# A change to a kernel

A Trainium2 kernel in Tile for eight cores. Each change is traced through the code before it is run; then its result is given, and at the end why.

## The inputs

From the reference program:

~~~python
kernel_name = 'mk_perceiver_d1_seqx_r8_81eca4'
~~~

The reference program's inputs, by name, type and shape, before any split over the cores:

~~~text
x: bfloat16 [1, 64, 128]
ctx_768: bfloat16 [1, 6272, 96]
L0_xattn_Wq: bfloat16 [128, 1024]
L0_xattn_Wk: bfloat16 [96, 1024]
L0_xattn_Wv: bfloat16 [96, 1024]
L0_xattn_Wout: bfloat16 [1024, 128]
L0_xattn_bout: bfloat16 [128]
L0_attn_Wq: bfloat16 [128, 128]
L0_attn_Wk: bfloat16 [128, 128]
L0_attn_Wv: bfloat16 [128, 128]
L0_attn_Wo: bfloat16 [128, 128]
L0_attn_qn_w: bfloat16 [8]
L0_attn_kn_w: bfloat16 [8]
L0_ffn_Wg: bfloat16 [128, 8]
L0_ffn_W1: bfloat16 [8, 128, 512]
L0_ffn_b1: bfloat16 [8, 512]
L0_ffn_W2: bfloat16 [8, 512, 128]
L0_ffn_b2: bfloat16 [8, 128]
L0_ffn_Ws1: bfloat16 [128, 512]
L0_ffn_bs1: bfloat16 [512]
L0_ffn_Ws2: bfloat16 [512, 128]
L0_ffn_bs2: bfloat16 [128]
~~~

## The kernel

This version passes the check below.

~~~python
import numpy as np
import concourse.bass as bass
from concourse import mybir
ALL = ("core_a", "core_b", "hbm")
BF = mybir.dt.bfloat16
F32 = mybir.dt.float32
ACT = mybir.ActivationFunctionType
ALU = mybir.AluOpType
AX = mybir.AxisListType
G = [list(range(8))]
NT, KP = 7, 112
QS = 1.5 * 128.0 ** -0.5
QMAX, CMAX, SHIFT = 3.2, 42.0, 60.0
EPS32 = float(np.finfo(np.float32).eps)
def input_shard_spec():
    return {
        "ctx_768": (None, ALL, None),
        "L0_xattn_Wq": (None, ALL),
        "L0_xattn_Wk": (None, ALL),
        "L0_xattn_Wv": (None, ALL),
        "L0_xattn_Wout": (ALL, None),
        "L0_attn_Wq": (ALL, None),
        "L0_attn_Wk": (ALL, None),
        "L0_attn_Wv": (ALL, None),
        "L0_ffn_W1": (ALL, None, None),
        "L0_ffn_b1": (ALL, None),
        "L0_ffn_W2": (ALL, None, None),
        "L0_ffn_b2": (ALL, None),
        "L0_ffn_Ws1": (None, ALL),
        "L0_ffn_bs1": (ALL,),
        "L0_ffn_Ws2": (ALL, None),
    }
def kernel(tc, ins, outs):
    nc = tc.nc
    out = outs[0]
    w = ins
    pid = nc.sync.partition_id()
    E = mybir.EngineType
    with (
        tc.sbuf_pool(name="wts", bufs=1) as wp,
        tc.sbuf_pool(name="act", bufs=1) as ap,
        tc.psum_pool(name="res", bufs=1) as resp,
        tc.psum_pool(name="misc", bufs=2) as mp,
        tc.manual_schedule(engines={E.PE, E.DVE, E.Activation, E.SP}),
    ):
        V, S, PE = nc.vector, nc.scalar, nc.tensor
        x_sb = wp.tile([64, 128], BF, name="x_sb")
        ctxa = wp.tile([KP, NT, 98], BF, name="ctxa")
        wq = wp.tile([128, 128], BF, name="wq")
        wk = wp.tile([96, 128], BF, name="wk")
        wqkv = wp.tile([48, 128], BF, name="wqkv")
        w8 = wp.tile([128, 2, 8], BF, name="w8")
        wv = wp.tile([96, 128], BF, name="wv")
        wout = wp.tile([128, 128], BF, name="wout")
        wo = wp.tile([128, 128], BF, name="wo")
        bout = wp.tile([1, 128], BF, name="bout")
        w1 = wp.tile([128, 576], BF, name="w1")
        brow = wp.tile([5, 128], BF, name="brow")
        wg = wp.tile([128, 9], BF, name="wg")
        w2 = wp.tile([128, 4, 128], BF, name="w2")
        ws2 = wp.tile([128, 128], BF, name="ws2")
        rows = wp.tile([2, 128], BF, name="rows")
        ld = nc.sync.dma_start
        warm = wp.tile([128, 512], BF, name="warm")
        V.memset(warm[:], 0.0)
        one256 = wp.tile([1, 256], BF, name="one256")
        V.memset(one256[:], 1.0)
        V.memset(ctxa[:, :, 96:97], 1.0)
        ld(out=x_sb[:], in_=w["x"][0])
        S.dma_start(out=wq[:], in_=w["L0_xattn_Wq"][:, :])
        ld(out=wk[:], in_=w["L0_xattn_Wk"][:, :])
        S.dma_start(out=ctxa[:, :, 0:96], in_=w["ctx_768"][0].rearrange("(p t) c -> p t c", t=NT))
        ld(out=wqkv[0:16, :], in_=w["L0_attn_Wk"][:, :])
        ld(out=wqkv[16:32, :], in_=w["L0_attn_Wq"][:, :])
        ld(out=wqkv[32:48, :], in_=w["L0_attn_Wv"][:, :])
        ld(out=wv[:], in_=w["L0_xattn_Wv"][:, :])
        ld(out=wout[:], in_=w["L0_xattn_Wout"][:, :])
        ld(out=bout[:], in_=w["L0_xattn_bout"][:].unsqueeze(0))
        for i, nm in enumerate(("L0_attn_qn_w", "L0_attn_kn_w")):
            ld(out=w8[:, i, :], in_=w[nm][:].unsqueeze(0).broadcast_to((128, 8)))
        ld(out=wo[:], in_=w["L0_attn_Wo"][:, :])
        ld(out=w1[:, 0:512], in_=w["L0_ffn_W1"][0])
        ld(out=w1[:, 512:576], in_=w["L0_ffn_Ws1"][:, :])
        ld(out=wg[:, 0:8], in_=w["L0_ffn_Wg"][:, :])
        ld(out=wg[:, 8:9], in_=w["L0_ffn_Wg"][:, bass.ds(pid, 1)])
        ld(out=w2[:], in_=w["L0_ffn_W2"][0].rearrange("(c p) h -> p c h", p=128))
        ld(out=ws2[0:64, :], in_=w["L0_ffn_Ws2"][:, :])
        ident = wp.tile([128, 128], BF, name="ident")
        nc.gpsimd.memset(ident[:], 0.0)
        nc.gpsimd.affine_select(out=ident[:], in_=ident[:], compare_op=ALU.not_equal, fill=1.0, base=0,
                                pattern=[[-1, 128]], channel_multiplier=1)
        i64 = ident[0:64, 0:64]
        cmat = wp.tile([128, 128], BF, name="cmat")
        nc.gpsimd.memset(cmat[:], -1.0 / 128)
        nc.gpsimd.affine_select(out=cmat[:], in_=cmat[:], compare_op=ALU.not_equal, fill=127.0 / 128, base=0,
                                pattern=[[-1, 128]], channel_multiplier=1)
        epst = wp.tile([128, 1], F32, name="epst")
        V.memset(epst[:], 1e-5)
        tl = ap.tile([1, 1], F32, name="tl")
        qk_all = ap.tile([98, 8, 64], BF, name="qk_all")
        qk_all_s = ap.tile([96, 8, 64], BF, name="qk_all_s")
        ones = wp.tile([128, 128], BF, name="ones")
        nc.gpsimd.memset(ones[:], 1.0)
        nc.gpsimd.memset(qk_all[96:98], -1e30)
        nc.gpsimd.memset(qk_all[96:97], -SHIFT)
        tiny = wp.tile([1, 97], BF, name="tiny")
        nc.gpsimd.memset(tiny[:], 0.0)
        nc.gpsimd.memset(tiny[:, 96:97], 1e-30)
        wvo = wp.tile([97, 129], BF, name="wvo")
        nc.gpsimd.memset(wvo[:], 0.0)
        nc.gpsimd.memset(wvo[96:97, 128:129], 1.0)
        wt = wp.tile([128, 96], BF, name="wt")
        nc.gpsimd.memset(wt[:], 0.0)
        we = wp.tile([128, 8], F32, name="we")
        top = wp.tile([128, 8], F32, name="top")
        nc.gpsimd.memset(top[:], 1e-9)
        nc.gpsimd.memset(top[:, 0:2], 1.0 + 1e-9)
        vmask = wp.tile([128, 16], BF, name="vmask")
        nc.gpsimd.memset(vmask[:], 0.0)
        nc.gpsimd.memset(vmask[0:64, 0:8], 1.0)
        nc.gpsimd.memset(vmask[64:128, 8:16], 1.0)
        orow = wp.tile([1, 128], BF, name="orow")
        nc.gpsimd.memset(orow[:], 1.0)
        sel2 = wp.tile([2, 2, 2, 64], BF, name="sel2")
        nc.gpsimd.memset(sel2[:], 0.0)
        for i, v in enumerate((2.0, 0.25)):
            nc.gpsimd.affine_select(out=sel2[:, i], in_=sel2[:, i], compare_op=ALU.not_equal, fill=v, base=0,
                                    pattern=[[-1, 2], [0, 64]], channel_multiplier=1)
        sel2f = sel2[:].rearrange("p i h t -> p i (h t)")
        w1c = wp.tile([128, 640], BF, name="w1c")
        nc.gpsimd.memset(w1c[:, 576:640], 0.0)
        wgc = wp.tile([128, 9], BF, name="wgc")
        nc.gpsimd.memset(brow[:], 0.0)
        nc.gpsimd.memset(ws2[64:128, :], 0.0)
        sel5 = wp.tile([5, 5, 64], BF, name="sel5")
        nc.gpsimd.memset(sel5[:], 0.0)
        nc.gpsimd.affine_select(out=sel5[:], in_=sel5[:], compare_op=ALU.not_equal, fill=1.0, base=0,
                                pattern=[[-1, 5], [0, 64]], channel_multiplier=1)
        ld(out=brow[0:4, :], in_=w["L0_ffn_b1"][0].rearrange("(c f) -> c f", c=4))
        ld(out=brow[4:5, 0:64], in_=w["L0_ffn_bs1"][:].unsqueeze(0))
        ld(out=rows[:, 0:64], in_=w["L0_ffn_b2"][0].rearrange("(h f) -> h f", h=2))
        ld(out=rows[:, 64:128], in_=w["L0_ffn_bs2"][:].rearrange("(h f) -> h f", h=2))
        def mtile(shape, nm, dt=F32):
            return mp.tile(shape, dt, name=nm, tag="m")
        def transpose(in_, nm):
            p = in_.shape[0]
            ps = mtile([in_.shape[1], p], nm + "tp", BF)
            PE.transpose(ps[:], in_, ident[0:p, 0:p])
            return ps
        def dummy(ps, n, width, fresh):
            for _ in range(n):
                PE.matmul(ps, warm[:, 0:128], warm[:, 0:width], start=fresh, stop=fresh, skip_group_check=True)
        rbank = resp.tile([128, 512], F32, name="rbank")
        resid = rbank[:, 0:128]
        warm_up = lambda n, width=128, fresh=True: dummy(rbank[:, 128 : 128 + width], n, width, fresh)
        def halves(dsts, lhsT, rhs, stop=False):
            for h in range(2):
                PE.matmul(dsts[h], lhsT, rhs[:, 64 * h : 64 * h + 64], start=False, stop=stop,
                          skip_group_check=True)
        def landing(nm):
            return [
                ap.tile([97, 8, 64], BF, name="O_all" + nm),
                ap.tile([64, 8, 128], BF, name="part_all" + nm),
                ap.tile([128, 65], BF, name="oT_all" + nm),
                ap.tile([128, 8, 64], BF, name="ye_all" + nm),
            ]
        fast_bufs, safe_bufs = landing(""), landing("_s")
        mx_all = ap.tile([128, 8, 4], F32, name="mx_all")
        with tc.collective(
            replica_groups=G, shared_outs=[t[:] for t in (qk_all, qk_all_s, mx_all, *fast_bufs, *safe_bufs)], sems=11
        ) as cc:
            s0, s0s, sm, *sems = cc.sems
            fast_sems, safe_sems = sems[:4], sems[4:]
            dummy(rbank[:], 4, 512, True)
            xtp = transpose(x_sb[:], "x")
            st = ap.tile([64, 6], F32, name="l1st")
            V.bn_stats(st[:], x_sb[:])
            xT = ap.tile([128, 64], BF, name="xT")
            V.tensor_copy(xT[:], xtp[:])
            warm_up(3)
            xcp = mtile([128, 64], "xcp")
            PE.matmul(xcp[:], cmat[:], xT[:], start=True, stop=True)
            mv1 = ap.tile([64, 2], F32, name="l1mv")
            V.bn_aggr(mv1[:], st[:])
            xcT = ap.tile([128, 64], BF, name="xcT")
            V.tensor_copy(xcT[:], xcp[:])
            sd1 = ap.tile([64, 1], F32, name="l1sd")
            S.activation(sd1[:], mv1[:, 1:2], ACT.Sqrt, bias=epst[0:64, :])
            wktp = transpose(wk[:], "wk")
            wkT = wp.tile([128, 96], BF, name="wkT")
            S.copy(wkT[:], wktp[:])
            warm_up(2)
            qps = mtile([128, 64], "qps")
            PE.matmul(qps[:], wq[:], xcT[:], start=True, stop=True)
            qT = ap.tile([128, 64], BF, name="qT")
            V.tensor_copy(qT[:], qps[:])
            rs1 = ap.tile([64, 1], F32, name="l1rs")
            V.reciprocal(rs1[:], sd1[:])
            diag = ap.tile([64, 64], BF, name="diag")
            V.tensor_scalar(diag[:], i64, rs1[:], QS, ALU.mult, ALU.mult)
            thr = ap.tile([64, 1], F32, name="thr")
            V.tensor_scalar(thr[:], mv1[:, 1:2], 1e-5, (QMAX / QS) ** 2, ALU.add, ALU.mult)
            warm_up(4)
            ups = mtile([64, 96], "ups")
            PE.matmul(ups[:], qT[:], wkT[:], start=True, stop=True)
            usq = ap.tile([64, 96], F32, name="usq")
            n2 = ap.tile([64, 1], F32, name="n2")
            S.activation(usq[:], ups[:], ACT.Square, accum_out=n2[:])
            u = ap.tile([64, 96], BF, name="u")
            S.copy(u[:], ups[:])
            diagg = ap.tile([64, 64], BF, name="diagg")
            V.scalar_tensor_tensor(diagg[:], n2[:].broadcast_to((64, 64)), thr[:], diag[:], ALU.is_le, ALU.mult)
            csq = ap.tile([KP, NT, 96], BF, name="csq")
            c2 = ap.tile([KP, 2], F32, name="c2")
            V.scalar_tensor_tensor(csq[:, 0:4, :], ctxa[:, 0:4, 0:96], 1.0, ctxa[:, 0:4, 0:96], ALU.mult, ALU.mult, accum_out=c2[:, 0:1])
            S.activation(csq[:, 4:7, :], ctxa[:, 4:7, 0:96], ACT.Square, accum_out=c2[:, 1:2])
            V.tensor_scalar(ctxa[:, :, 97:98], c2[:, 0:1].unsqueeze(1).broadcast_to((KP, NT, 1)), c2[:, 1:2], CMAX * CMAX, ALU.add, ALU.is_gt)
            warm_up(7)
            kps = mtile([96, 64], "kps")
            PE.matmul(kps[:], u[:], diagg[:], start=True, stop=True)
            qkT = ap.tile([96, 64], BF, name="qkT")
            S.copy(qkT[:], kps[:])
            inc = cc.remote_dma_broadcast_einops(qk_all[0:96], qkT[:], remote_sem=s0, repeat="R p f -> S p R f")
            ctxT = wp.tile([98, NT, KP], BF, name="ctxT")
            ps = mtile([98, NT, KP], "ctxtp", BF)
            for t in range(NT):
                PE.transpose(ps[:, t, :], ctxa[:, t, :], ident[0:KP, 0:KP])
            V.tensor_copy(ctxT[:, 0:2], ps[:, 0:2])
            V.tensor_copy(ctxT[:, 2:7], ps[:, 2:7])
            wvtp = transpose(wv[:], "wv")
            wvT = wp.tile([128, 96], BF, name="wvT")
            V.tensor_copy(wvT[:], wvtp[:])
            warm_up(7)
            cc.wait_inc(s0, inc, acquire=[qk_all[0:96]])
            def run(safe):
                if safe:
                    O_all, part_all, oT_all, ye_all = safe_bufs
                    s1, s2, s3, s4 = safe_sems
                    dm = lambda n, **kw: None
                    kps = mtile([96, 64], "kps")
                    PE.matmul(kps[:], u[:], diag[:], start=True, stop=True)
                    qkT = ap.tile([96, 64], BF, name="qkT_s")
                    V.tensor_copy(qkT[:], kps[:])
                    inc = cc.remote_dma_broadcast_einops(qk_all_s[:], qkT[:], remote_sem=s0s, repeat="R p f -> S p R f")
                    cc.wait_inc(s0s, inc, acquire=[qk_all_s[:]])
                    qk2 = qk_all_s[:].rearrange("p a b -> p (a b)")
                    cT = ctxT[0:96]
                else:
                    O_all, part_all, oT_all, ye_all = fast_bufs
                    s1, s2, s3, s4 = fast_sems
                    dm = warm_up
                    qk2 = qk_all[:].rearrange("p a b -> p (a b)")
                    cT = ctxT[:]
                with tc.psum_pool(name="pa", bufs=1) as pa:
                    opsA = pa.tile([97, 256], F32, name="opsA")
                    opsB = rbank[0:97, 0:256]
                    Ps = []
                    groups = ((0,), (1, 2), (3, 4), (5,), (6,))
                    def scores(g):
                        n = len(groups[g])
                        spt = pa.tile([128, 2, 512], F32, name="sp", tag="sp", bufs=2)
                        sp = spt[0:KP]
                        for i, t in enumerate(groups[g]):
                            PE.matmul(sp[:, i, :], cT[:, t, :], qk2, start=True, stop=not safe)
                            if safe:
                                PE.matmul(sp[:, i, :], ones[:, 0:KP], nmd[:].rearrange("p a b -> p (a b)"), start=False, stop=True)
                        P = ap.tile([KP, 2, 512], BF, name="P", tag="P", bufs=5)
                        S.activation(P[:, 0:n, :], sp[:, 0:n, :], ACT.Exp)
                        Ps.append(P)
                    def pv(g):
                        for i, t in enumerate(groups[g]):
                            PE.matmul(opsA[:], ctxa[:, t, 0:97], Ps[g][:, i, 0:256], start=False, stop=(t == NT - 1))
                            PE.matmul(opsB, ctxa[:, t, 0:97], Ps[g][:, i, 256:512], start=False, stop=(t == NT - 1))
                    if safe:
                        mx = ap.tile([128, 4], F32, name="mx")
                        kT = cT.rearrange("p t k -> p (t k)")
                        for b in range(4):
                            sq4 = pa.tile([128, 2, 512], F32, name="sp", tag="sp", bufs=2)
                            for i in range(2):
                                PE.matmul(sq4[:, i, 0:392], qk2[:, 128 * b : 128 * b + 128], kT[:, 392 * i : 392 * i + 392],
                                          start=True, stop=True)
                            V.tensor_reduce(mx[:, b : b + 1], sq4[:, :, 0:392], AX.XY, ALU.max)
                        inc = cc.remote_dma_broadcast_einops(mx_all[:], mx[:], remote_sem=sm, repeat="R p f -> S p R f")
                        cc.wait_inc(sm, inc, acquire=[mx_all[:]])
                        mxg = ap.tile([128, 4], F32, name="mxg")
                        V.tensor_reduce(mxg[:], mx_all[:].rearrange("p r f -> p f r"), AX.X, ALU.max)
                        nmd = ap.tile([128, 4, 128], BF, name="nmd")
                        for b in range(4):
                            V.tensor_scalar(nmd[:, b, :], ident[:], mxg[:, b : b + 1], -1.0, ALU.mult, ALU.mult)
                    scores(0)
                    scores(1)
                    for o in (opsA[:], opsB):
                        PE.matmul(o, tiny[:], one256[:], start=True, stop=False)
                    scores(2)
                    pv(0)
                    if not safe:
                        ps = mtile([128, 512], "w1cps")
                        PE.matmul(ps[:], cmat[:], w1[:, 0:512], start=True, stop=True)
                        V.tensor_copy(w1c[:, 0:512], ps[:])
                    scores(3)
                    pv(1)
                    scores(4)
                    pv(2)
                    pv(3)
                    wsum = wp.tile([48, 2], F32, name="wsum")
                    V.tensor_reduce(wsum[:, 0:1], wqkv[:], AX.X, ALU.add)
                    V.tensor_scalar(wsum[:, 1:2], wsum[:, 0:1], 1.0 / 128, None, ALU.mult)
                    wqkvc = wp.tile([48, 128], BF, name="wqkvc")
                    V.tensor_scalar(wqkvc[:], wqkv[:], wsum[:, 1:2], None, ALU.subtract)
                    wqs = wp.tile([128, 8], F32, name="wqs")
                    V.scalar_tensor_tensor(wqs[:], w8[:, 0, :], 8.0 ** -0.5, w8[:, 1, :], ALU.mult, ALU.mult)
                    pv(4)
                    O_sb = ap.tile([97, 512], BF, name="O_sb")
                    V.tensor_copy(O_sb[:, 0:256], opsA[:])
                    S.copy(O_sb[:, 256:512], opsB)
                    S.activation(tl[:], epst[0:1, :], ACT.Sqrt)
                inc = cc.remote_dma_broadcast_einops(O_all[:], O_sb[:], remote_sem=s1, rearrange="R p (S q) -> S p R q")
                with tc.psum_pool(name="pb", bufs=1) as pb:
                    wvb = mtile([128, 256], "wvops")
                    ps = wvb[0:96, 0:128]
                    PE.matmul(ps, wvT[:], wout[:], start=True, stop=True)
                    if not safe:
                        wgb = mtile([128, 73], "wgcps")
                        PE.matmul(wgb[:, 0:64], cmat[:], w1[:, 512:576], start=True, stop=True)
                        PE.matmul(wgb[:, 64:73], cmat[:], wg[:], start=True, stop=True)
                        dummy(wvb[:, 128:256], 3, 128, False)
                    dm(4)
                    V.tensor_copy(wvo[0:96, 0:128], ps)
                    x1T = pb.tile([128, 64], F32, name="x1T", tag="t1")
                    PE.matmul(x1T[:], x_sb[:], i64, start=True, stop=False, skip_group_check=True)
                    PE.matmul(x1T[:], bout[:], orow[:, 0:64], start=False, stop=False, skip_group_check=True)
                    id2 = wp.tile([64, 2, 64], BF, name="id2")
                    V.tensor_copy(id2[:], i64.unsqueeze(1).broadcast_to((64, 2, 64)))
                    id2f = id2[:].rearrange("p a b -> p (a b)")
                    if not safe:
                        V.tensor_copy(w1c[:, 512:576], wgb[:, 0:64])
                        V.tensor_copy(wgc[:], wgb[:, 64:73])
                    wqp = transpose(wqkvc[:], "wqkv")
                    V.tensor_copy(wt[:, 0:48], wqp[:])
                    V.tensor_copy(wt[:, 48:56], wqp[:, 0:8])
                    V.tensor_copy(wt[:, 72:80], wqp[:, 8:16])
                    V.tensor_tensor(wt[:, 80:96].rearrange("p (h d) -> p h d", h=2), wqp[:, 16:32].rearrange("p (h d) -> p h d", h=2),
                                    wqs[:].unsqueeze(1).broadcast_to((128, 2, 8)), ALU.mult)
                    PE.matmul(resid, id2f, x_sb[:], start=True, stop=False, skip_group_check=True)
                    PE.matmul(resid, orow[:, 0:128], bout[:], start=False, stop=False, skip_group_check=True)
                    pps = mtile([64, 129], "pps")
                    cc.wait_inc(s1, inc, acquire=[O_all[:]])
                    for r in range(8):
                        PE.matmul(pps[:], O_all[:, r, :], wvo[:], start=(r == 0), stop=(r == 7))
                    rl = ap.tile([64, 1], F32, name="rl")
                    V.reciprocal(rl[:], pps[:, 128:129])
                    part = ap.tile([64, 128], BF, name="part")
                    V.tensor_scalar(part[:], pps[:, 0:128], rl[:], None, ALU.mult)
                    inc = cc.remote_dma_broadcast_einops(part_all[:], part[:], remote_sem=s2, repeat="R p f -> S p R f")
                    ok = ap.tile([64, 2], BF, name="ok")
                    V.tensor_scalar(ok[:, 0:1], n2[:], thr[:], None, ALU.is_le)
                    V.scalar_tensor_tensor(ok[:, 1:2], pps[:, 128:129], 1e-27, ok[:, 0:1], ALU.is_ge, ALU.mult)
                    nbad = ap.tile([KP, 1], BF, name="nbad")
                    V.tensor_scalar(nbad[:], ctxa[:, 0, 97:98], -1.0, None, ALU.mult)
                    wotp = transpose(wo[:], "wo")
                    woT = wp.tile([128, 128], BF, name="woT")
                    V.tensor_copy(woT[:], wotp[:])
                    hA = pb.tile([128, 3, 64], F32, name="hA")
                    hBb = pb.tile([128, 8, 64], F32, name="hB")
                    hB = hBb[:, 0:2]
                    dummy(hBb[:].rearrange("p a b -> p (a b)"), 1, 512, True)
                    PE.matmul(hA[:].rearrange("p a b -> p (a b)"), brow[:], sel5[:, 2:5, :].rearrange("p a b -> p (a b)"),
                              start=True, stop=False, skip_group_check=True)
                    PE.matmul(hB.rearrange("p a b -> p (a b)"), brow[:], sel5[:, 0:2, :].rearrange("p a b -> p (a b)"),
                              start=False, stop=False, skip_group_check=True)
                    ybank = pb.tile([128, 512], F32, name="y1")
                    y1 = ybank[:, 0:64]
                    r2s = (ybank[0:64, 256:320], hBb[64:128, 7, :])
                    dummy(ybank[:], 1, 512, True)
                    dm = (lambda n, **kw: None) if safe else (lambda n: dummy(ybank[:, 128:256], n, 128, False))
                    dm(10)
                    cc.wait_inc(s2, inc, acquire=[part_all[:]])
                    for r in range(8):
                        PE.matmul(x1T[:], part_all[:, r, :], i64, start=False, stop=(r == 7), skip_group_check=True)
                    for r in range(8):
                        PE.matmul(resid, id2f, part_all[:, r, :], start=False, stop=(r == 7), skip_group_check=True)
                    x1b = ap.tile([128, 64], BF, name="x1b")
                    S.copy(x1b[:], x1T[:])
                    qkv = mtile([128, 48], "qkv")
                    for h in range(2):
                        PE.matmul(qkv[64 * h : 64 * h + 64, :], x1b[:], wt[:, 0:48], start=True, stop=True)
                    kqp = pb.tile([16, 3, 64], F32, name="kqp", tag="t2")
                    for i in range(3):
                        PE.matmul(kqp[:, i, :], wt[:, 48 + 16 * i : 64 + 16 * i], x1b[:], start=True, stop=True)
                    st = ap.tile([128, 6], F32, name="l2st")
                    V.bn_stats(st[:], resid)
                    mv = ap.tile([128, 2], F32, name="l2mv")
                    V.bn_aggr(mv[:], st[:])
                    sq = ap.tile([64, 32], F32, name="sq")
                    S.activation(sq[:], qkv[0:64, 0:32], ACT.Square)
                    kq = ap.tile([16, 3, 64], BF, name="kq")
                    S.copy(kq[:], kqp[:])
                    ms4 = ap.tile([64, 4], F32, name="ms4")
                    V.tensor_reduce(ms4[:], sq[:].rearrange("p (g d) -> p g d", d=8), AX.X, ALU.add)
                    epsv = ap.tile([64, 1], F32, name="epsv")
                    V.tensor_scalar(epsv[:], mv[0:64, 1:2], 1e-5, EPS32, ALU.add, ALU.mult)
                    sd2 = ap.tile([128, 1], F32, name="sd2")
                    S.activation(sd2[:], mv[:, 1:2], ACT.Sqrt, bias=epst[:])
                    s4t = ap.tile([64, 4], F32, name="s4t")
                    S.activation(s4t[:], ms4[:], ACT.Sqrt, scale=0.125, bias=epsv[:])
                    dm(6)
                    sps = mtile([64, 2, 64], "sps")
                    PE.matmul(sps[:].rearrange("p a b -> p (a b)"), kq[:, 2, :], kq[:, 0:2, :].rearrange("p a b -> p (a b)"), start=True, stop=True)
                    rk = ap.tile([64, 2], BF, name="rk")
                    with nc.allow_low_precision(reason="key rms factor as a bf16 matmul operand"):
                        V.reciprocal(rk[:], s4t[:, 0:2])
                    rq = ap.tile([64, 2], F32, name="rq")
                    V.reciprocal(rq[:], s4t[:, 2:4])
                    dm(4)
                    rkp = pb.tile([64, 2, 64], F32, name="rkp", tag="t2")
                    for h in range(2):
                        PE.matmul(rkp[:, h, :], rk[:, h : h + 1].broadcast_to((64, 64)), i64, start=True, stop=True)
                    sraw = ap.tile([64, 2, 64], F32, name="sraw")
                    V.tensor_copy(sraw[:], sps[:])
                    rs2 = ap.tile([128, 1], F32, name="rs2")
                    V.reciprocal(rs2[:], sd2[:])
                    sc = [ap.tile([64, 64], F32, name="sc0"), ap.tile([64, 64], F32, name="sc1")]
                    nmx = [ap.tile([64, 1], F32, name="nmx0"), ap.tile([64, 1], F32, name="nmx1")]
                    for h in range(2):
                        V.scalar_tensor_tensor(sc[h][:], rkp[:, h, :], rq[:, h : h + 1], sraw[:, h, :], ALU.mult, ALU.mult)
                    for h in range(2):
                        V.tensor_reduce(nmx[h][:], sc[h][:], AX.X, ALU.max, negate=True)
                    vbd = ap.tile([128, 16], BF, name="vbd")
                    V.scalar_tensor_tensor(vbd[:], qkv[:, 32:48], rs2[:], vmask[:], ALU.mult, ALU.mult)
                    rlp = pb.tile([16, 65], F32, name="rlp", tag="t2")
                    dm(15)
                    PE.matmul(y1, sel2f[:, 0, :], rows[:, 0:64], start=False, stop=False, skip_group_check=True)
                    halves(r2s, i64, x_sb)
                    halves(r2s, orow[:, 0:64], bout)
                    PE.matmul(rlp[:, 64:65], ones[0:64, 0:16], ok[:, 1:2], start=True, stop=False)
                    PE.matmul(rlp[:, 64:65], ones[0:KP, 0:16], nbad[:], start=False, stop=True)
                    pe = ap.tile([64, 2, 64], BF, name="pe")
                    l2 = ap.tile([64, 2], F32, name="l2")
                    for h in range(2):
                        S.activation(pe[:, h, :], sc[h][:], ACT.Exp, bias=nmx[h][:], accum_out=l2[:, h : h + 1])
                    petp = transpose(pe[:].rearrange("p a b -> p (a b)"), "pe")
                    pT = ap.tile([128, 64], BF, name="pT")
                    S.copy(pT[:], petp[:])
                    S.activation(tl[:], epst[0:1, :], ACT.Sqrt)
                    rlx = ap.tile([64, 2, 8], BF, name="rlx")
                    with nc.allow_low_precision(reason="softmax normaliser as a bf16 matmul operand"):
                        V.reciprocal(rlx[:], l2[:].unsqueeze(2).broadcast_to((64, 2, 8)))
                    dm(1)
                    PE.matmul(rlp[:, 0:64], rlx[:].rearrange("p a b -> p (a b)"), i64, start=True, stop=True)
                    num = mtile([16, 64], "num")
                    PE.matmul(num[:], vbd[:], pT[:], start=True, stop=True)
                    rlT = ap.tile([16, 64], F32, name="rlT")
                    V.tensor_copy(rlT[:], rlp[:, 0:64])
                    oT = ap.tile([16, 65], BF, name="oT")
                    V.tensor_copy(oT[:, 64:65], rlp[:, 64:65])
                    V.tensor_tensor(oT[:, 0:64], num[:], rlT[:], ALU.mult)
                    inc = cc.remote_dma_broadcast_einops(oT_all[:], oT[:], remote_sem=s3, repeat="R p f -> S (R p) f")
                    dm(16)
                    cc.wait_inc(s3, inc, acquire=[oT_all[:]])
                    PE.matmul(resid[0:64, :], oT_all[:, 0:64], woT[:], start=False, stop=True, skip_group_check=True)
                    PE.matmul(x1T[:], woT[:], oT_all[:, 0:64], start=False, stop=True, skip_group_check=True)
                    st = ap.tile([64, 6], F32, name="l3st")
                    V.bn_stats(st[:], resid[0:64, :])
                    mv = ap.tile([64, 2], F32, name="l3mv")
                    V.bn_aggr(mv[:], st[:])
                    x3T = ap.tile([128, 64], F32, name="x3T")
                    S.copy(x3T[:], x1T[:])
                    sd3 = ap.tile([64, 1], F32, name="l3sd")
                    S.activation(sd3[:], mv[:, 1:2], ACT.Sqrt, bias=epst[0:64, :])
                    halves(r2s, oT_all[:, 0:64], woT)
                    rs3 = ap.tile([64, 1], BF, name="l3rs")
                    with nc.allow_low_precision(reason="layernorm factor as a bf16 matmul operand"):
                        V.reciprocal(rs3[:], sd3[:])
                    dm(14)
                    rb3 = mtile([128, 64], "rb3")
                    PE.matmul(rb3[:], rs3[:].broadcast_to((64, 128)), i64, start=True, stop=True)
                    xnT = ap.tile([128, 64], BF, name="xnT3")
                    V.tensor_tensor(xnT[:], x3T[:], rb3[:], ALU.mult)
                    dm(3)
                    lg = mtile([128, 9], "lg")
                    for h in range(2):
                        PE.matmul(lg[64 * h : 64 * h + 64, :], xnT[:], wgc[:], start=True, stop=True)
                    for c, hh, j in ((4, hA, 2), (2, hA, 0), (3, hA, 1), (0, hB, 0), (1, hB, 1)):
                        PE.matmul(hh[:, j, :], w1c[:, c * 128 : (c + 1) * 128], xnT[:], start=False, stop=True, skip_group_check=True)
                    thA = ap.tile([128, 3, 64], F32, name="thA")
                    S.activation(thA[:], hA[:], ACT.Tanh, scale=0.5)
                    srt = ap.tile([128, 9], F32, name="srt")
                    V.max(srt[:, 0:8], lg[:, 0:8])
                    V.tensor_copy(srt[:, 8:9], lg[:, 8:9])
                    d = ap.tile([128, 9], F32, name="d")
                    V.tensor_scalar(d[:], srt[:], srt[:, 0:1], None, ALU.subtract)
                    e = ap.tile([128, 9], F32, name="e")
                    thB = ap.tile([128, 2, 64], F32, name="thB")
                    S.activation(thB[:], hB, ACT.Tanh, scale=0.5)
                    S.activation(e[:], d[:], ACT.Exp)
                    cw = ap.tile([128, 2], F32, name="cw")
                    V.tensor_scalar(cw[:, 0:1], srt[:, 8:9], srt[:, 1:2], 0.5, ALU.is_ge, ALU.mult)
                    aA = ap.tile([128, 3, 64], BF, name="aA")
                    V.scalar_tensor_tensor(aA[:], thA[:], 1.0, hA[:], ALU.add, ALU.mult)
                    den = ap.tile([128, 2], F32, name="den")
                    V.scalar_tensor_tensor(we[:], e[:, 0:8], 1.0, top[:], ALU.mult, ALU.mult, accum_out=den[:, 0:1])
                    aB = ap.tile([128, 2, 64], BF, name="aB")
                    V.scalar_tensor_tensor(aB[:], thB[:], 1.0, hB, ALU.add, ALU.mult)
                    V.reciprocal(den[:, 1:2], den[:, 0:1])
                    V.scalar_tensor_tensor(cw[:, 1:2], e[:, 8:9], den[:, 1:2], cw[:, 0:1], ALU.mult, ALU.mult)
                    y2 = mtile([128, 64], "y2")
                    dm(12)
                    PE.matmul(y2[:], sel2f[:, 1, :], rows[:, 64:128], start=True, stop=False, skip_group_check=True)
                    halves((y2[0:64, :], y2[64:128, :]), aA[:, 2, :], ws2, stop=True)
                    for c, aa, j in ((2, aA, 0), (3, aA, 1), (0, aB, 0), (1, aB, 1)):
                        halves((y1[0:64, :], y1[64:128, :]), aa[:, j, :], w2[:, c, :], stop=(c == 1))
                    sh = ap.tile([128, 64], F32, name="sh")
                    S.mul(sh[:], y2[:], 0.05)
                    ye = ap.tile([128, 64], BF, name="ye")
                    V.scalar_tensor_tensor(ye[:], y1, cw[:, 1:2], sh[:], ALU.mult, ALU.add)
                    inc = cc.remote_dma_broadcast_einops(ye_all[:], ye[:], remote_sem=s4, repeat="R p f -> S p R f")
                    flag = None
                    if not safe:
                        fps = mtile([1, 1], "fps")
                        PE.matmul(fps[:], ones[:, 0:1], oT_all[:, 64:65], start=True, stop=True)
                        bad = ap.tile([1, 1], mybir.dt.int32, name="bad")
                        V.tensor_scalar(bad[:], fps[:], -1.0, 128.0 * 64.0, ALU.mult, ALU.add)
                        flag = nc.values_load(bad[:], min_val=0, max_val=1 << 20)
                    for r in range(8):
                        halves(r2s, i64, part_all[:, r, :])
                    cc.wait_inc(s4, inc, acquire=[ye_all[:]])
                    for r in range(8):
                        for h in range(2):
                            PE.matmul(r2s[h], ident[:, 64 * h : 64 * h + 64], ye_all[:, r, :], start=False, stop=(r == 7),
                                      skip_group_check=True)
                    fin = ap.tile([64, 128], BF, name="fin")
                    V.tensor_copy(fin[:, 0:64], r2s[0])
                    S.copy(fin[:, 64:128], r2s[1])
                ld(out=out[0], in_=fin[:])
                return flag
            flag = run(False)
            with tc.If(flag > 0):
                run(True)
~~~

## The check

Each version is built for the chip and then run in the instruction-level simulator with its race detector on. The run must end, and the outputs must be finite and agree with the reference within bounds. A version can fail by a data race, a semaphore race, a deadlock, NaN or inf, wrong values, a read of memory that it has not written, or a refusal by the build. The simulator fills memory that was never written with NaN and refuses most reads of bytes that still belong to an earlier tile. Tile gives a tile its slot at its first write; tiles of one tag take their slots in the order in which the code first writes them, while other ready work may be reordered; a deadlock over slots is found when the kernel is built.

## Change 1, to the kernel above

~~~diff
--- before.py
+++ after.py
@@ -106,9 +106,9 @@
         tiny = wp.tile([1, 97], BF, name="tiny")
         nc.gpsimd.memset(tiny[:], 0.0)
         nc.gpsimd.memset(tiny[:, 96:97], 1e-30)
-        wvo = wp.tile([97, 129], BF, name="wvo")
+        wvo = wp.tile([97, 2, 65], BF, name="wvo")
         nc.gpsimd.memset(wvo[:], 0.0)
-        nc.gpsimd.memset(wvo[96:97, 128:129], 1.0)
+        nc.gpsimd.memset(wvo[96:97, :, 64:65], 1.0)
         wt = wp.tile([128, 96], BF, name="wt")
         nc.gpsimd.memset(wt[:], 0.0)
         we = wp.tile([128, 8], F32, name="we")
@@ -160,7 +160,7 @@
         def landing(nm):
             return [
                 ap.tile([97, 8, 64], BF, name="O_all" + nm),
-                ap.tile([64, 8, 128], BF, name="part_all" + nm),
+                ap.tile([128, 8, 64], BF, name="part_all" + nm),
                 ap.tile([128, 65], BF, name="oT_all" + nm),
                 ap.tile([128, 8, 64], BF, name="ye_all" + nm),
             ]
@@ -302,6 +302,11 @@
                     scores(4)
                     pv(2)
                     pv(3)
+                    id2 = wp.tile([128, 2, 64], BF, name="id2")
+                    for h in range(2):
+                        g = slice(64 * h, 64 * h + 64)
+                        V.tensor_copy(id2[g], ident[g, g].unsqueeze(1).broadcast_to((64, 2, 64)))
+                    id2f = id2[:].rearrange("p a b -> p (a b)")
                     wsum = wp.tile([48, 2], F32, name="wsum")
                     V.tensor_reduce(wsum[:, 0:1], wqkv[:], AX.X, ALU.add)
                     V.tensor_scalar(wsum[:, 1:2], wsum[:, 0:1], 1.0 / 128, None, ALU.mult)
@@ -325,13 +330,10 @@
                         PE.matmul(wgb[:, 64:73], cmat[:], wg[:], start=True, stop=True)
                         dummy(wvb[:, 128:256], 3, 128, False)
                     dm(4)
-                    V.tensor_copy(wvo[0:96, 0:128], ps)
+                    V.tensor_copy(wvo[0:96, :, 0:64], ps.rearrange("p (h f) -> p h f", h=2))
                     x1T = pb.tile([128, 64], F32, name="x1T", tag="t1")
                     PE.matmul(x1T[:], x_sb[:], i64, start=True, stop=False, skip_group_check=True)
                     PE.matmul(x1T[:], bout[:], orow[:, 0:64], start=False, stop=False, skip_group_check=True)
-                    id2 = wp.tile([64, 2, 64], BF, name="id2")
-                    V.tensor_copy(id2[:], i64.unsqueeze(1).broadcast_to((64, 2, 64)))
-                    id2f = id2[:].rearrange("p a b -> p (a b)")
                     if not safe:
                         V.tensor_copy(w1c[:, 512:576], wgb[:, 0:64])
                         V.tensor_copy(wgc[:], wgb[:, 64:73])
@@ -341,20 +343,21 @@
                     V.tensor_copy(wt[:, 72:80], wqp[:, 8:16])
                     V.tensor_tensor(wt[:, 80:96].rearrange("p (h d) -> p h d", h=2), wqp[:, 16:32].rearrange("p (h d) -> p h d", h=2),
                                     wqs[:].unsqueeze(1).broadcast_to((128, 2, 8)), ALU.mult)
-                    PE.matmul(resid, id2f, x_sb[:], start=True, stop=False, skip_group_check=True)
+                    PE.matmul(resid, id2f[0:64, :], x_sb[:], start=True, stop=False, skip_group_check=True)
                     PE.matmul(resid, orow[:, 0:128], bout[:], start=False, stop=False, skip_group_check=True)
-                    pps = mtile([64, 129], "pps")
+                    pps = mtile([128, 65], "pps")
                     cc.wait_inc(s1, inc, acquire=[O_all[:]])
                     for r in range(8):
-                        PE.matmul(pps[:], O_all[:, r, :], wvo[:], start=(r == 0), stop=(r == 7))
-                    rl = ap.tile([64, 1], F32, name="rl")
-                    V.reciprocal(rl[:], pps[:, 128:129])
-                    part = ap.tile([64, 128], BF, name="part")
-                    V.tensor_scalar(part[:], pps[:, 0:128], rl[:], None, ALU.mult)
+                        for h in range(2):
+                            PE.matmul(pps[64 * h : 64 * h + 64, :], O_all[:, r, :], wvo[:, h, :], start=(r == 0), stop=(r == 7))
+                    rl = ap.tile([128, 1], F32, name="rl")
+                    V.reciprocal(rl[:], pps[:, 64:65])
+                    part = ap.tile([128, 64], BF, name="part")
+                    V.tensor_scalar(part[:], pps[:, 0:64], rl[:], None, ALU.mult)
                     inc = cc.remote_dma_broadcast_einops(part_all[:], part[:], remote_sem=s2, repeat="R p f -> S p R f")
                     ok = ap.tile([64, 2], BF, name="ok")
                     V.tensor_scalar(ok[:, 0:1], n2[:], thr[:], None, ALU.is_le)
-                    V.scalar_tensor_tensor(ok[:, 1:2], pps[:, 128:129], 1e-27, ok[:, 0:1], ALU.is_ge, ALU.mult)
+                    V.scalar_tensor_tensor(ok[:, 1:2], pps[0:64, 64:65], 1e-27, ok[:, 0:1], ALU.is_ge, ALU.mult)
                     nbad = ap.tile([KP, 1], BF, name="nbad")
                     V.tensor_scalar(nbad[:], ctxa[:, 0, 97:98], -1.0, None, ALU.mult)
                     wotp = transpose(wo[:], "wo")
@@ -376,9 +379,13 @@
                     dm(10)
                     cc.wait_inc(s2, inc, acquire=[part_all[:]])
                     for r in range(8):
-                        PE.matmul(x1T[:], part_all[:, r, :], i64, start=False, stop=(r == 7), skip_group_check=True)
+                        for h in range(2):
+                            g = slice(64 * h, 64 * h + 64)
+                            PE.matmul(x1T[g, :], part_all[g, r, :], ident[g, g], start=False, stop=(r == 7), skip_group_check=True)
                     for r in range(8):
-                        PE.matmul(resid, id2f, part_all[:, r, :], start=False, stop=(r == 7), skip_group_check=True)
+                        for h in range(2):
+                            g = slice(64 * h, 64 * h + 64)
+                            PE.matmul(resid[:, g], id2f[g, :], part_all[g, r, :], start=False, stop=(r == 7), skip_group_check=True)
                     x1b = ap.tile([128, 64], BF, name="x1b")
                     S.copy(x1b[:], x1T[:])
                     qkv = mtile([128, 48], "qkv")
@@ -430,8 +437,6 @@
                     rlp = pb.tile([16, 65], F32, name="rlp", tag="t2")
                     dm(15)
                     PE.matmul(y1, sel2f[:, 0, :], rows[:, 0:64], start=False, stop=False, skip_group_check=True)
-                    halves(r2s, i64, x_sb)
-                    halves(r2s, orow[:, 0:64], bout)
                     PE.matmul(rlp[:, 64:65], ones[0:64, 0:16], ok[:, 1:2], start=True, stop=False)
                     PE.matmul(rlp[:, 64:65], ones[0:KP, 0:16], nbad[:], start=False, stop=True)
                     pe = ap.tile([64, 2, 64], BF, name="pe")
@@ -522,7 +527,11 @@
                         V.tensor_scalar(bad[:], fps[:], -1.0, 128.0 * 64.0, ALU.mult, ALU.add)
                         flag = nc.values_load(bad[:], min_val=0, max_val=1 << 20)
                     for r in range(8):
-                        halves(r2s, i64, part_all[:, r, :])
+                        for h in range(2):
+                            PE.matmul(r2s[h], ident[:, 64 * h : 64 * h + 64], part_all[:, r, :], start=False, stop=False,
+                                      skip_group_check=True)
+                    halves(r2s, i64, x_sb)
+                    halves(r2s, orow[:, 0:64], bout)
                     cc.wait_inc(s4, inc, acquire=[ye_all[:]])
                     for r in range(8):
                         for h in range(2):
~~~

### Trace

1. The diff in its order.
- `wvo` becomes `[97, 2, 65]`, with its one at `[96:97, :, 64:65]`.
- `part_all`, fast and safe, becomes `[128, 8, 64]`.
- `id2` becomes `[128, 2, 64]` and is built earlier, inside pool `pa`, from two diagonal blocks of `ident`.
- The `wvo` copy from PSUM is split by half, and the old `id2` goes.
- The first `resid` matmul takes `id2f[0:64, :]`.
- `pps` becomes `[128, 65]`, with two matmuls per rank; `rl`, `part` and the `ok` source follow.
- The `x1T` and `resid` sums over `part_all` become pairs whose operands start at partition 0 or 64.
- Two `halves(r2s, ...)` lines move later, and the `part_all` sum into `r2s` uses full-height operands.

2. Is every byte of `wvo` written before it is read? `memset(wvo[:], 0.0)` covers all 97 × 130 elements. Row 96 gets 1.0 at column 64 of each half. `V.tensor_copy(wvo[0:96, :, 0:64], ps.rearrange(...))` moves a `[96, 2, 64]` view of the 128 columns of `ps`, feature 64h+f to `[h, f]`. Column 64 of rows 0..95 stays zero, so product column 64 is the row-96 sum for both halves. Closed by those three writes.

3. `pps`: h=0 writes partitions 0..63 and h=1 writes 64..127, both with K=97 starting at row 0. At r=0 each half uses `start=True`. The Trainium skill's PSUM page limits that clear to the quadrants written, so h=1 clears quadrants 2 and 3 only and leaves h=0's bits. At r=3 both add; at r=7 both finish. Each row is 260 bytes, within one bank. `rl` is `[128, 1]` and `part` is `[128, 64]`: partition 64h+q holds query q, features 64h onward. The row sum sits in both halves, so the division is right. `ok` takes `pps[0:64, 64:65]`, 64 partitions against `ok[:, 0:1]`. Values hold.

4. Exchange: `part[:]` `[128, 64]` with `repeat="R p f -> S p R f"` lands in `part_all[:]` `[128, 8, 64]`, the same form as `ye` into `ye_all`. Semaphore `s2` and the wait `cc.wait_inc(s2, inc, acquire=[part_all[:]])` are kept, and both shapes come from `landing`, so the shared outputs agree. The bytes per rank are equal: 64 × 128 before and 128 × 64 now. No semaphore question is left.

5. `id2`: h=0 copies `ident[0:64, 0:64]` twice across, and h=1 copies `ident[64:128, 64:128]`. Both are single-input Vector copies with input and output in one quadrant. All 128 partitions are written, from the pool `wp`, which outlives `pa`. Row 64+q then has ones at columns q and 64+q. `id2f` is defined before its uses. Inside the loops `g` is a slice; `scores(g)` and `pv(g)` have their own parameter of that name. No unwritten read appears.

6. `r2s`: `dummy(ybank[:], 1, 512, True)` and the same on `hBb` zero the banks and set the bits long before. All later adds use `start=False`. With `part_all[:, r, :]` as moving operand and `ident[:, 64h:64h+64]` stationary, K=128 and the output is rows 64h..64h+63 of that rank's `part`, shape `[64, 64]`, which matches `r2s[h]`. The moved residual and bias lines add once each before the final read, and the last ye matmul still follows them. These start at row 0, so the addition order is only a rounding matter.

7. The `x1T` pair. For r=0, h=0: stationary `part_all[0:64, 0, :]`, moving `ident[0:64, 0:64]`, output `x1T[0:64, :]`. For h=1 the operands start at partition 64 and the output at `x1T[64:128, :]`. Values: output (f, q) receives part(64h+q, f), the right transpose. The row tiles differ (0 and 64), and so do the output quadrants (0-1 against 2-3). Is one bank shared at the same time? Yes, the bank of `x1T`, but no quadrant. The skill's measured collision is per bank and quadrant, while the quoted AWS guide bars different row tiles from one bank outright. This place is doubtful by itself.

8. The `resid` pair. For r=0, h=0: stationary `id2f[0:64, :]` (K=64, M=128), moving `part_all[0:64, 0, :]`, output `resid[:, 0:64]`, all four quadrants. For h=1: `id2f[64:128, :]`, moving `part_all[64:128, 0, :]`, output `resid[:, 64:128]`, all four quadrants again. `resid = rbank[:, 0:128]`, so both outputs are in the one bank of `rbank`, bytes 0..255 and 256..511. The columns are disjoint and the sums would be right.

9. Can the two run together? Rows 0..63 and rows 64..127 are distinct row groups. The skill's TensorE page has matmuls on distinct row groups running concurrently, starts about 4 ns apart. Start and end order in the queue does not keep their streams apart. Each moves 64 columns, so overlap is expected. The loop issues h=0, h=1, h=0, h=1 over r=0..7, sixteen matmuls alternating row tile, with nothing waiting between them.

10. Does any line order them? No semaphore lies between the two halves. Tile's dependency tracking gives two TensorE instructions queue order only, and the exception that the Tile page names is two row tiles writing one bank, where it advises giving each row tile its own PSUM tile. The PSUM page reports that writes from different row tiles of one tiling mode into one bank and quadrant raise the collision. Here the quadrants coincide in full, at 64 fp32 columns per matmul.

11. Does the code before the change contain the same? There `id2f`, `part_all`, `i64`, `orow` and `bout` all start at partition 0, and the half outputs through `halves` differ only in columns or column tile. No operand of a matmul started at row 64, so the hazard is new.

12. Weighing: shapes, values, semaphores and initial writes hold. The fault met first is the alternating row tiles on `x1T` and, more surely, on `resid`, one bank and all four quadrants with no ordering. It lies on the fast path and on every schedule. The forecast is a PSUM bank conflict, with the remaining doubt in how strictly the detector treats two TensorE writes.

Verdict before the run: it fails with a data race (chance of passing: 25 in 100).

### Result

The version failed with a data race.

~~~text
concourse.bass_interp.WorkerRaceCondition: Worker process crashed during simulation: 1 (exit code 1), 2 (exit code 1), 3 (exit code 1), 4 (exit code 1), 5 (exit code 1), 6 (exit code 1), 7 (exit code 1), 8 (exit code 1)
Worker 1 raised bass_rust.PsumBankConflict: PSUM bank conflict (core 0): PE WRITE(rbank_209) and the earlier PE WRITE(rbank_209) both use PSUM bank 0, partitions 0-31, and nothing orders them: the earlier instruction is PE instruction #256 and engine PE is only synchronized with PE instructions through #192. PSUM collision: two Tensor Engine matmuls from different row tiles (stationary operands at SBUF partitions 0 and 64, tiling mode 64x128) write the same PSUM bank quadrant (partitions 0-127 and 0-127) without ordering. The PE array runs different row tiles of one tiling mode concurrently; o [cut]
Prior Instruction I-468 :  PE Matmult out=[dt.float32@rbank_209_set:[[512, 128], [1, 64]]] in=[dt.bfloat16@part_all_211_set:[[512, 64], [1, 64]], dt.bfloat16@id2_355_set:[[128, 64], [1, 128]]] start_tensor_calc=False stop_tensor_calc=False tile_size=(64, 128) tile_position=(0, 0) ldweights=False  layer=timed_kernel
Current Instruction I-469 :  PE Matmult out=[dt.float32@rbank_209_set+64:[[512, 128], [1, 64]]] in=[dt.bfloat16@part_all_211_set+32768:[[512, 64], [1, 64]], dt.bfloat16@id2_355_set+8192:[[128, 64], [1, 128]]] start_tensor_calc=False stop_tensor_calc=False tile_size=(64, 128) tile_position=(64, 0) ldweights=False  layer=timed_kernel
Prior Instruction Traceback:
File "kernel.py", line 545, in kernel
flag = run(False)
File "kernel.py", line 388, in run
PE.matmul(resid[:, g], id2f[g, :], part_all[g, r, :], start=False, stop=(r == 7), skip_group_check=True)
~~~

## Trying a fix

Steps 8 to 10 found it: I-468 and I-469 are the `resid` pair, `tile_position` (0, 0) and (64, 0), both on all partitions of `rbank_209`; PE #256 is synchronized only through #192. The message is cut. Both `part_all` sums get full-height operands; `x1T` is mended as step 7's doubtful place.

~~~diff
--- before.py
+++ after.py
@@ -382,9 +382,11 @@
                         for h in range(2):
                             g = slice(64 * h, 64 * h + 64)
-                            PE.matmul(x1T[g, :], part_all[g, r, :], ident[g, g], start=False, stop=(r == 7), skip_group_check=True)
+                            PE.matmul(x1T[g, :], part_all[:, r, :], ident[:, g], start=False, stop=(r == 7), skip_group_check=True)
                     for r in range(8):
                         for h in range(2):
                             g = slice(64 * h, 64 * h + 64)
-                            PE.matmul(resid[:, g], id2f[g, :], part_all[g, r, :], start=False, stop=(r == 7), skip_group_check=True)
+                            for d in range(2):
+                                PE.matmul(resid[64 * d : 64 * d + 64, g], ident[:, g], part_all[:, r, :], start=False, stop=(r == 7),
+                                          skip_group_check=True)
                     x1b = ap.tile([128, 64], BF, name="x1b")
                     S.copy(x1b[:], x1T[:])
~~~

Every `part_all` matmul now contracts all 128 partitions from row 0, so no two row tiles remain; `ident[:, g]` picks the half, and `d` writes both copies of the queries by column tile. The `r2s` sum has the same form. The earlier start on `resid` covers all its quadrants and columns, so the adds hold. The `resid` sum grows from 16 to 32 matmuls. The remaining risk is a fault later in the kernel that the stop hid, for example in the moved `r2s` lines. Chance of passing: 88 in 100.

The patched version passed the check.

The run confirms that full-height operands for both `part_all` sums satisfy the check; the patched version was not run on a chip. The patch cures the fault, since no two row tiles write `resid` any more. It gives up the two 64-row halves and the upper half of `id2`, which nothing reads now, and each rank takes four `resid` matmuls instead of two. This run does not prove the need of the `x1T` change. In the message #256 is the earlier instruction of the pair, and it is engine PE that is synchronized with PE instructions only through #192.

## Why change 1 failed

The deciding rule is in the message and in the Trainium skill's PSUM page: different row tiles of one tiling mode may run at once, and queue order does not keep their writes to one bank quadrant apart. Before the change, every matmul over `part_all` had its operands at partition 0. A chip would meet the fault too: the page measured error 1004 at four or more fp32 columns per matmul, and here there are 64.

The trace in hindsight. The forecast was right, and steps 8 to 10 decided it. Step 11 holds in its "No operand of a matmul started at row 64": `ident[:, 64 * h : 64 * h + 64]` starts at column 64 but at partition 0. Its "differ only in columns or column tile" leaves out that the two `r2s` outputs also lie in two tiles, `ybank` and `hBb`, and so in two banks. Step 5 is loose in "input and output in one quadrant": each copy covers 64 partitions, two quadrants, and what agrees is the quadrant in which input and output start. Step 12 counts `x1T` into the fault, though less surely than `resid`. The message names only `resid`, although the `x1T` sum stands before it in the code, which suggests that the checker accepts disjoint quadrants. The patched version moved `x1T` to full height as well, and step 7's doubt stays open for a chip. Step 12's doubt about two TensorE writes is settled for the checker: it reports them.

To carry over. When matmuls of one tiling mode take their operands from different row tiles, as here from partitions 0 and 64, check whether their outputs share a PSUM bank and quadrant, since program order on TensorE does not separate different row tiles of one tiling mode there.
